# A change to a kernel

A Trainium2 kernel in raw Bass. Each change is traced through the code before it is run; then its result is given, and at the end why.

## The inputs

The reference program's inputs, by name, type and shape:

~~~text
x: float32 [16, 128, 256]
ctx_512: float32 [16, 128, 64]
L0_attn_conv_w: float32 [8192, 1, 4]
L0_attn_w_qkv: float32 [256, 8192]
L0_attn_w_z: float32 [256, 4096]
L0_attn_w_b: float32 [256, 32]
L0_attn_w_a: float32 [256, 32]
L0_attn_w_out: float32 [4096, 256]
L0_attn_dt_bias: float32 [32]
L0_attn_A_log: float32 [32]
L0_attn_norm_w: float32 [128]
L0_ffn_Wr: float32 [256, 7]
L0_ffn_br: float32 [7]
L0_ffn_gate_bias: float32 [7]
L0_ffn_Wup: float32 [7, 256, 256]
L0_ffn_bup: float32 [7, 256]
L0_ffn_Wgate: float32 [7, 256, 256]
L0_ffn_bgate: float32 [7, 256]
L0_ffn_Wdown: float32 [7, 256, 256]
L0_ffn_bdown: float32 [7, 256]
L0_ffn_Wsu: float32 [256, 256]
L0_ffn_bsu: float32 [256]
L0_ffn_Wsg: float32 [256, 256]
L0_ffn_bsg: float32 [256]
L0_ffn_Wsd: float32 [256, 256]
L0_ffn_bsd: float32 [256]
~~~

## The kernel

This version passes the check below. Parts that the changes do not touch are left out, as marked.

~~~python
import concourse.bass as bass
from concourse import mybir
from contextlib import ExitStack
B, S, H = 16, 128, 256
HV, HK = 32, 16
NSTEP = 4 * HK
LAG3, LAG4 = 8, 9
EARLY = 5
SLOTS = 9
RING = 12
NT = NSTEP + LAG4
NEG = -1.0e30
C_ONE, C_NW, C_M2, C_MQ, C_M1, C_PH, C_MH = 0, 1, 2, 3, 7, 9, 13
C_DG, C_NK, C_R2, C_SK, C_NQ, C_SS, C_RR, C_XS = 184, 24, 32, 144, 48, 96, 112, 128
C_DT, C_AL = 144, 176
W_KQ, W_V, W_Z = 0, 512, 1024
Q_BUP, Q_BGT, Q_WR, Q_BR, Q_GB, Q_W8, Q_MK = 0, 16, 32, 48, 56, 64, 72
Q_ST, Q_AG, Q_RS = 96, 192, 224
Q_MX, Q_RC, Q_XO = 256, 288, 320
Q_G, Q_BG, Q_F1, Q_F2, Q_T, Q_S, Q_P = 576, 608, 640, 672, 704, 736, 768
Q_ST2, Q_AG2, Q_RS2 = 832, 844, 848
XB, UB, SB = 4096, 16384, 17408
INV_OPS = 39
SEMS = """ld_x ld_small ld_kq ld_v ld_z ld_wo0 ld_wo1 ld_rows0 ld_rows1 ld_ctx ld_c st_rows st_out
# ... lines 25 to 32 left out
score smax exp w_tr wt_act wt_dve pv ot_sb o_tr att ln0 pow0 ln1 pow1
x2_tr x2_T gate_mm route route_exp p_tr p_T bias_mm y_bias
up u gate g_silu glu down y_exp""".split()
PE_ORDER = ("s0 s1 s2 ua0 T1 ua1 s3 s4 s5 r2 ub0 ub1 r0 n s6 s7 ga0 ga1 r3 w0 w1 gb0 r1 w2 w3 gb1 r4 w4 da0 v0 w5 w6 "
            "da1 t0 w7 db0 db1 v1").split()
ACT_ORDER = "s0 E1 ua0 s1 ua1 s2 r2 s3 ub0 s4 ub1 s5 r0 n s6 ga0 s7 ga1 r3 w0 w1 gb0 w2 w3 gb1 w4 e0 w5 w6 w7".split()
DVE_ORDER = "s0 s1 s2 X1 s3 s4 s5 r2 s6 s7 ga0 ga1 r1 w0 w1 gb0 w2 w3 gb1 r4 w4 da0 w5 w6 x0 da1 w7 db0 db1".split()
POOL_ORDER = "X1 n".split()
def mixed_steps(order):
    for b in range(B + 5):
        e0 = 2 * (b - 5)
        for step in order:
            kind, i = step[0], int(step[-1]) if step[-1].isdigit() else 0
            if kind in "swvetx" and b < B:
                yield kind, b, i
            elif kind in "VETX" and 0 <= b - 1 < B:
                yield kind.lower(), b - 1, i
            elif kind == "n" and b + 1 < B:
                yield kind, b + 1, 0
            elif step in ("r0", "r1") and 4 <= b <= B and b % 4 == 0:
                yield step, b // 4 - 1, 0
            elif step in ("r2", "r3", "r4") and 5 <= b <= B + 1 and b % 4 == 1:
                yield step, b // 4 - 1, 0
            elif kind in "ugd" and b >= 5:
                yield kind, e0 + (step[1] == "b"), i
        if b >= 5 and e0 % 8 == 6:
            yield "f", e0 // 8, 0
def decoder_layer(nc, x, ctx_kv, conv_w, w_qkv, w_z, w_b, w_a, w_out, dt_bias, a_log, norm_w,
                  wr, br, gate_bias, wup, bup, wgate, bgate, wdown, bdown, wsu, bsu, wsg, bsg, wsd, bsd,
                  out):
    f32 = mybir.dt.float32
    f32r = mybir.dt.float32r
    ALU = mybir.AluOpType
    ACT = mybir.ActivationFunctionType
    AX = mybir.AxisListType
    st = ExitStack()
    with st:
        width = {}
        def sb(name, *dims):
            n = 1
            for d in dims:
                n *= d
            t = st.enter_context(nc.sbuf_tensor(name, [128, n], f32))
            width[name] = n
            return t
        def at(t, off, dims, p0=0, pn=128):
            w = width[t.name]
            return bass.AP(t, p0 * w + off, [[w, pn]] + [list(d) for d in dims])
        PS = [st.enter_context(nc.psum_tensor(f"ps{i}", [128, 512], f32)) for i in range(8)]
        for i in range(8):
            width[PS[i].name] = 512
        def ps(i, off=0, dims=((1, 512),), p0=0, pn=128):
            return at(PS[i], off, dims, p0, pn)
        sem = {k: st.enter_context(nc.semaphore("s_" + k)) for k in SEMS}
        sem_e = [st.enter_context(nc.semaphore(f"s_ld_e{e8}")) for e8 in range(8)]
        ld_rows = [sem["ld_rows0"], sem["ld_rows1"]]
        ld_wo = [sem["ld_wo0"], sem["ld_wo1"]]
        scratch = nc.dram_tensor("decay_rows", [HV, B, S], f32).ap()
        x_scr = nc.dram_tensor("x_blocks", [2, 4, 32, 32, 32], f32).ap()
        tt_scr = nc.dram_tensor("tt_blocks", [2, 4, 32, 32, 32], f32).ap()
        tn_scr = nc.dram_tensor("tn_blocks", [2, 4, 32, 32, 32], f32).ap()
        Y = sb("Y", B, H)
        BP = sb("BP", SLOTS, 8, 2, 128)
        TTF = sb("TTF", 8, 128)
        TA = sb("TA", 8, 64)
        U1 = sb("U1", 8, 32)
        U2 = sb("U2", 8, 64)
        WO = sb("WO", 2, 2, 256)
        EB = sb("EB", 2, 2, 4, 128)
        A1 = sb("A1", 2, 4, 128)
        A2 = sb("A2", 2, 4, 128)
        SQ = sb("SQ", 4, 2, 128)
        Q2 = sb("Q2", 4, 128)
        SZ = sb("SZ", 2, 4, 2, 128)
        DL = sb("DL", 8, 128)
        X = sb("X", 32, 32)
        TI = sb("TI", 32, 32)
        TM = sb("TM", 1024)
        UT = sb("UT", 256)
        HJ = sb("HJ", B, HV)
        CW = sb("CW", 64, 4)
        IDN = sb("IDN", 128)
        TRI = sb("TRI", 128)
        SM = sb("SM", 208)
        with ExitStack() as first:
            def sbr(name, n, dt=f32r):
                t = first.enter_context(nc.sbuf_tensor(name, [128, n], dt))
                width[name] = n
                return t
            XH, XL = sbr("XH", 4096), sbr("XL", 4096)
            WH, WL = sbr("WH", 1536), sbr("WL", 1536)
            WR = sbr("WR", 1536, f32)
            VV = sbr("VV", 1024, f32)
        KB = sb("KB", 32, 128)
        SC = sb("SC", 32, 128)
        WT = sb("WT", 32, 128)
        full = [[1, 1024]]
        idn = at(IDN, 0, [[1, 128]])
        one = at(SM, C_ONE, [[1, 1]])
        pr8 = range(8)
        def q(off, dims, p0=0, pn=128):
            return at(A1, off, dims, p0, pn)
        def kq_buf(n):
            return A2 if n < 6 and n % 2 else A1
        def z_half(m, i):
            return at(SZ, (m % 2) * 1024 + i * 512, [[1, 512]])
        def slot(n, off, dims, p0=0, pn=128):
            return at(BP, (n % SLOTS) * 2048 + off, dims, p0, pn)
        def y_row(b):
            return at(Y, b * 256, [[1, 256]])
        def x2_buf(g):
            return (A2, SZ)[g % 2]
        def u_buf(idx, off, dims):
            return at(BP, UB + off, dims) if idx % 2 == 0 else at(DL, off, dims)
        def s_buf(idx, off, dims):
            return at(SQ, off, dims) if idx % 2 == 0 else at(BP, SB + off, dims)
        def we(e8, part):
            return XB + e8 * 1536 + part * 512
        with nc.Block() as block:
# ... lines 152 to 164 left out
                def load_kq(hk):
                    if hk:
                        sp.wait_ge(sem["lo_kq"], hk)
                    for i, c in enumerate((HK * 128 + hk * 128, hk * 128)):
                        sp.dma_start(at(WR, W_KQ + i * 128, [[256, 2], [1, 128]]),
                                     w_qkv[:, c:c + 128].rearrange("(k p) n -> p k n", p=128)).then_inc(sem["ld_kq"], 16)
                def load_v(hk):
                    c = 2 * HK * 128 + 2 * hk * 128
                    if hk:
                        sp.wait_ge(sem["lo_v"], hk)
                    sp.dma_start(at(WR, W_V, [[256, 2], [1, 256]]),
                                 w_qkv[:, c:c + 256].rearrange("(k p) n -> p k n", p=128)).then_inc(sem["ld_v"], 16)
                def load_z(hk):
                    if hk:
                        sp.wait_ge(sem["lo_z"], hk)
                    else:
                        sp.wait_ge(sem["ba_ps"], 2)
                    sp.dma_start(at(WR, W_Z, [[256, 2], [1, 256]]),
                                 w_z[:, hk * 256:hk * 256 + 256].rearrange("(k p) n -> p k n", p=128)).then_inc(sem["ld_z"], 16)
                def load_wo(hk):
                    if hk >= 2:
                        sp.wait_ge(sem["out_mm"], 2 * (4 * (hk - 2) + 3) + 2)
                    sp.dma_start(at(WO, (hk % 2) * 512, [[256, 2], [1, 256]]),
                                 w_out[hk * 256:hk * 256 + 256, :].rearrange("(v p) n -> p v n", p=128)).then_inc(ld_wo[hk % 2], 16)
                def store_x(n):
                    j, g = divmod(n, 4)
                    sp.wait_ge(sem["bp"], 2 * n + 2)
                    if j >= 2:
                        sp.wait_ge(sem["ld_xb"], 16 * (j - 1))
                    for c in range(4):
                        sp.dma_start(x_scr[j % 2, c, 8 * g:8 * g + 8].rearrange("i s t -> s i t"),
                                     slot(n, 32 * c, [[256, 8], [1, 32]], 32 * c, 32)).then_inc(sem["st_x"], 16)
                def load_x(j):
                    sp.wait_ge(sem["st_x"], 256 * (j + 1))
                    if j:
                        sp.wait_ge(sem["inv"], INV_OPS * j)
                    sp.dma_start(at(X, 0, full), x_scr[j % 2].rearrange("c i s t -> (c i) (s t)")).then_inc(sem["ld_xb"], 16)
                def store_t(j):
                    sp.wait_ge(sem["inv"], INV_OPS * (j + 1))
                    if j >= 2:
                        sp.wait_ge(sem["ld_tt"], 256 * (j - 1))
                    sp.dma_start(tt_scr[j % 2].rearrange("c i s t -> (c i) (s t)"), at(TI, 0, full)).then_inc(sem["st_t"], 16)
                    sp.wait_ge(sem["tn"], j + 1)
                    if j >= 2:
                        sp.wait_ge(sem["ld_ta"], 192 * (j - 1))
                    sp.dma_start(tn_scr[j % 2].rearrange("c i s t -> (c i) (s t)"), at(TM, 0, full)).then_inc(sem["st_tn"], 16)
                def load_ta(m):
                    j, g = divmod(m, 4)
                    if g == 0:
                        sp.wait_ge(sem["st_tn"], 16 * (j + 1))
                    if m:
                        sp.wait_ge(sem["u2"], m)
                    for c, off in enumerate((0, 32, 0)):
                        sp.dma_start(at(TA, off, [[64, 8], [1, 32]], 32 * c, 32),
                                     tn_scr[j % 2, c, 8 * g:8 * g + 8].rearrange("i s t -> s i t")).then_inc(sem["ld_ta"], 16)
                def load_tt(m):
                    j, g = divmod(m, 4)
                    if g == 0:
                        sp.wait_ge(sem["st_t"], 16 * (j + 1))
                    if m:
                        sp.wait_ge(sem["d_mm"], 2 * m)
                    else:
                        sp.wait_ge(sem["zeros"], 1)
                    for c in range(4):
                        sp.dma_start(at(TTF, 32 * c, [[128, 8], [1, 32]], 32 * c, 32),
                                     tt_scr[j % 2, c, 8 * g:8 * g + 8].rearrange("i s t -> s i t")).then_inc(sem["ld_tt"], 16)
                def load_rows(n):
                    hk, g = divmod(n, 4)
                    if n >= 2:
                        sp.wait_ge(sem["bp"], 2 * (n - 2) + 2)
                    for v in range(2):
                        h = 2 * hk + v
                        sp.dma_start(at(EB, (n % 2) * 1024 + v * 512, [[1, 512]]),
                                     scratch[h:h + 1, 4 * g:4 * g + 4, :].rearrange("o b t -> o (b t)").broadcast_to([128, 512])
                                     ).then_inc(ld_rows[n % 2], 16)
# ... lines 240 to 302 left out
            def _(pool):
                cst = sem["cst"]
                def select(ap, pattern, base, cm, fill, op, then):
                    pool.wait_ge(cst, then - 1)
                    pool.affine_select(out=ap, in_=ap, compare_op=op, fill=fill, base=base, pattern=pattern,
                                       channel_multiplier=cm).then_inc(cst, 1)
                def split_lo(name, off, j):
                    pool.wait_ge(sem["hi_" + name], j + 1)
                    pool.tensor_tensor(at(WL, off, [[1, 512]]), at(WR, off, [[1, 512]]), at(WH, off, [[1, 512]]).bitcast(f32),
                                       ALU.subtract).then_inc(sem["lo_" + name], 1)
                def scale_wo(hk):
                    w = at(WO, (hk % 2) * 512, [[1, 512]])
                    pool.wait_ge(ld_wo[hk % 2], 16 * (hk // 2 + 1))
                    if hk == 0:
                        pool.wait_ge(sem["ld_small"], 96)
                    pool.tensor_scalar(w, w, at(SM, C_NW, [[1, 1]]), 1.0, ALU.mult, ALU.mult).then_inc(sem["wo_scaled"], 1)
# ... lines 319 to 331 left out
                def block_keys(b):
                    pool.wait_ge(sem["x1_T"], 2 * b + 2)
                    if b >= 2:
                        pool.wait_ge(sem["score"], 8 * (b - 1))
                    elif b == 0:
                        pool.wait_ge(sem["d_mm"], 2 * NSTEP)
                        pool.wait_ge(sem["cc"], 5)
                    for hf in range(2):
                        pool.tensor_tensor(at(KB, (b % 2) * 1024 + hf * 512, [[128, 4], [1, 128]]),
                                           at(X, 512 + (b % 2) * 256 + hf * 128, [[0, 4], [1, 128]]),
                                           q(Q_MK, [[1, 4], [0, 128]]), ALU.mult).then_inc(sem["kb"], 1)
# ... lines 343 to 424 left out
                        pool.wait_ge(sem["ld_ctx"], 16)
                        pool.tensor_copy(at(EB, 0, [[9, 128], [1, 8]]), at(TI, 0, [[8, 128], [1, 8]])).then_inc(sem["cc"], 1)
                        block_keys(0)
                for kind, a, i in mixed_steps(POOL_ORDER):
                    if kind == "n":
                        block_keys(a)
                    elif kind == "x":
# ... lines 432 to 440 left out
            def _(act):
                def split_hi(name, off, j):
                    act.wait_ge(sem["ld_" + name], (32 if name == "kq" else 16) * (j + 1))
                    if j and name == "kq":
                        act.wait_ge(sem["kq_proj"], 8 * j)
                    if j and name == "v":
                        act.wait_ge(sem["v_proj"], 8 * j)
                    if j and name == "z":
                        act.wait_ge(sem["z_mm"], 8 * j)
                    act.activation(at(WH, off, [[1, 512]]), at(WR, off, [[1, 512]]), ACT.Copy).then_inc(sem["hi_" + name], 1)
                def kq_tap3(n):
                    back = n - 2 if n < 6 else n - 1
                    if back >= 0:
                        act.wait_ge(sem["kq_mm"], 2 * back + 2)
                        act.wait_ge(sem["sq"], back + 1)
                    if n == 0:
                        act.wait_ge(sem["ld_small"], 96)
                    for i, tile in enumerate((HK + n // 4, n // 4)):
                        act.wait_ge(sem["kq_proj"], 2 * n + 1 + i)
                        act.activation(at(kq_buf(n), i * 512, [[1, 512]]), ps(i), ACT.Copy,
                                       scale=at(CW, tile * 4 + 3, [[1, 1]])).then_inc(sem["kq_tap3"], 1)
                def decay_exp(n):
                    act.wait_ge(sem["dec"], 2 * n + 2)
                    act.activation(at(EB, (n % 2) * 1024, full), at(EB, (n % 2) * 1024, full), ACT.Exp).then_inc(sem["dec_exp"], 1)
                def x1_T(b):
                    act.wait_ge(sem["x1_tr"], b + 1)
                    if b >= 2:
                        act.wait_ge(sem["score"], 8 * (b - 1))
                    if b == 0:
                        act.wait_ge(sem["inv"], INV_OPS * HK)
                    act.activation(at(X, (b % 2) * 256, [[1, 256]]), ps(4, 0, [[1, 256]]), ACT.Copy,
                                   scale=8.0 ** -0.5).then_inc(sem["x1_T"], 1)
                    if b >= 2:
                        act.wait_ge(sem["kb"], 2 * (b - 1))
                    act.activation(at(X, 512 + (b % 2) * 256, [[1, 256]]), ps(4, 256, [[1, 256]]), ACT.Copy).then_inc(sem["x1_T"], 1)
                for i in range(8):
                    act.wait_ge(sem["x_raw"], i + 1)
                    act.activation(at(XH, i * 512, [[1, 512]]), at(BP, i * 512, [[1, 512]]), ACT.Copy).then_inc(sem["x_hi"], 1)
                split_hi("kq", W_KQ, 0)
                kq_tap3(0)
# ... lines 481 to 488 left out
                for n in range(NT):
# ... lines 490 to 505 left out
                    if s3:
                        act.wait_ge(sem["t64"], m + 1)
                        act.activation(at(TA, 0, [[64, 8], [1, 32]], 32, 32), ps(6, 256, [[1, 256]], 32, 32),
                                       ACT.Copy).then_inc(sem["t64_sb"], 1)
                    if sv:
                        if vn:
# ... lines 512 to 536 left out
                            act.activation(at(DL, i * 512, [[1, 512]]), ps(4 + i), ACT.Copy).then_inc(sem["on_T"], 1)
                    if s1:
                        act.wait_ge(sem["r2"], n + 1)
                        for b in range(4):
                            act.wait_ge(sem["kq_mm"], 2 * n + 1 + b // 2)
                            act.activation(at(SQ, b * 256, [[1, 256]]), ps(2 + b // 2, (b % 2) * 256, [[1, 256]]), ACT.Copy,
                                           scale=at(SM, C_R2 + b, [[1, 1]])).then_inc(sem["kqs"], 1)
                    if s3:
                        if s4:
                            act.wait_ge(sem["out_mm"], 2 * k + 2)
                        for i in range(2):
                            act.wait_ge(sem["d_mm"], 2 * m + 1 + i)
                            act.activation(at(DL, i * 512, [[1, 512]]), ps(4 + i), ACT.Copy).then_inc(sem["delta"], 1)
                    if sv:
                        act.wait_ge(sem["v_conv"], 6 * vn + 6)
                        act.activation(at(A2, 0, full), at(A2, 0, full), ACT.Silu).then_inc(sem["v_silu"], 1)
                    if EARLY <= n and n + 1 < NSTEP:
# ... lines 554 to 571 left out
                    if m == NSTEP - 1:
                        act.wait_ge(sem["ld_ctx"], 16)
                        act.wait_ge(sem["o_mm"], 2 * (NSTEP - 7) + 2)
                        for g in range(4):
                            act.activation(at(BP, 8 * g, [[32, 128], [1, 8]]), at(TI, 0, [[8, 128], [1, 8]]),
                                           ACT.Copy).then_inc(sem["ctx_rep"], 1)
                        x1_T(0)
                for kind, a, i in mixed_steps(ACT_ORDER):
                    if kind == "s":
                        act.wait_ge(sem["smax"], 8 * a + i + 1)
                        if a:
                            act.wait_ge(sem["w_tr"], 8 * (a - 1) + i + 1)
                        for h in range(4):
                            t = act.activation(at(SC, i * 512 + h * 128, [[1, 128]]), ps(5 + i % 3, h * 128, [[1, 128]]),
                                               ACT.Exp, bias=q(Q_MX + 4 * i + h, [[1, 1]]))
                        t.then_inc(sem["exp"], 1)
                    elif kind == "w" and i % 2:
                        act.wait_ge(sem["w_tr"], 8 * a + i + 1)
                        if a:
                            act.wait_ge(sem["pv"], 2 * (a - 1) + i // 4 + 1)
                        act.activation(at(WT, i * 512, [[1, 512]]), ps(5 + i % 3), ACT.Copy).then_inc(sem["wt_act"], 1)
                    elif kind == "n":
                        x1_T(a)
                    elif kind == "e":
                        act.wait_ge(sem["pv"], 2 * a + i + 1)
                        act.activation(at(TTF, i * 512, [[1, 512]]), ps(4), ACT.Copy).then_inc(sem["ot_sb"], 1)
                    elif kind == "r0":
                        for kt in range(2):
                            act.wait_ge(sem["x2_tr"], 2 * a + kt + 1)
                            if a >= 2:
                                act.wait_ge(sem["up"], 16 * (a - 1))
                            act.activation(at(x2_buf(a), kt * 512, [[1, 512]]), ps(2 + kt), ACT.Copy).then_inc(sem["x2_T"], 1)
                    elif kind == "r2":
                        act.wait_ge(sem["route"], 22 * a + 19)
                        act.activation(q(Q_T, [[8, 4], [1, 7]]), q(Q_G, [[8, 4], [1, 7]]), ACT.Exp).then_inc(sem["route_exp"], 1)
                    elif kind == "r3":
                        act.wait_ge(sem["p_tr"], a + 1)
                        if a:
                            act.wait_ge(sem["bias_mm"], 2 * a)
                        act.activation(at(U2, 0, [[1, 512]], 0, 8), ps(2, 0, [[1, 512]], 0, 8), ACT.Copy).then_inc(sem["p_T"], 1)
                    elif kind == "u":
                        act.wait_ge(sem["up"], 2 * a + i + 1)
                        if a >= 2:
                            act.wait_ge(sem["glu"], 2 * (a - 2) + 2)
                        if a == 0:
                            act.wait_ge(sem["bias_T"], 1)
                        act.activation(u_buf(a, i * 512, [[1, 512]]), ps(i), ACT.Identity,
                                       bias=q(Q_BUP + 8 * i + a % 8, [[1, 1]])).then_inc(sem["u"], 1)
# ... lines 620 to 626 left out
            def _(dve):
                def tap(name, n, buf, tiles, s):
                    for i, tile in enumerate(tiles):
                        acc = at(buf, i * 512 + s, [[128, 4], [1, 128 - s]])
                        if s == 1:
                            dve.wait_ge(sem[name + "_tap3"], 2 * n + 1 + i)
                        else:
                            dve.wait_ge(sem[name + "_conv"], 6 * n + 2 * (s - 2) + i + 1)
                        dve.scalar_tensor_tensor(acc, ps(i, 0, [[128, 4], [1, 128 - s]]), at(CW, tile * 4 + 3 - s, [[1, 1]]), acc,
                                                 ALU.mult, ALU.add).then_inc(sem[name + "_conv"], 1)
                def kq_tap(n, s):
                    tap("kq", n, kq_buf(n), (HK + n // 4, n // 4), s)
                def v_tap(n, s):
                    tap("v", n, A2, (32 + 2 * (n // 4), 33 + 2 * (n // 4)), s)
# ... lines 641 to 711 left out
                def pump(room):
                    nonlocal spare
                    spare = min(spare, 0.0) + room * rate
                    while spare > 0 and under_way:
                        cost = next(under_way[0], 0)
                        if cost == 0:
                            under_way.pop(0)
                        spare -= cost
                def norm_x1(g):
                    dve.wait_ge(sem["y_add"], 2 * (NSTEP - 4 + g) + 2)
# ... lines 722 to 733 left out
                def apply_x1(g):
                    dve.wait_ge(sem["ln_pow"], g + 1)
                    for b in range(4 * g, 4 * g + 4):
                        dve.tensor_scalar(y_row(b), y_row(b), q(Q_AG + 2 * b, [[1, 1]]), q(Q_RS + b, [[1, 1]]),
                                          ALU.subtract, ALU.mult).then_inc(sem["x1"], 1)
                def norm_rows(b, stats, aggr, rs, ln, power):
                    dve.bn_stats(q(stats, [[1, 6]]), y_row(b)).then_inc(ln, 1)
                    dve.wait_ge(ln, 4 * b + 1)
                    dve.bn_aggr(q(aggr, [[1, 2]]), q(stats, [[1, 6]])).then_inc(ln, 1)
                    dve.wait_ge(ln, 4 * b + 2)
                    dve.tensor_scalar(q(rs, [[1, 1]]), q(aggr + 1, [[1, 1]]), 1e-5, None, ALU.add).then_inc(ln, 1)
                    dve.wait_ge(power, b + 1)
                    dve.tensor_scalar(y_row(b), y_row(b), q(aggr, [[1, 1]]), q(rs, [[1, 1]]), ALU.subtract,
                                      ALU.mult).then_inc(ln, 1)
# ... lines 748 to 796 left out
                for n in range(NT):
# ... lines 798 to 848 left out
                            dve.wait_ge(sem["kqs"], 4 * n)
                        dve.reciprocal(at(SM, C_R2, [[1, 4]]), at(SM, C_NK, [[1, 4]])).then_inc(sem["r2"], 1)
# ... lines 851 to 864 left out
                                dve.wait_ge(sem["y_add"], 2 * (k - 4) + 1 + i)
                            dve.tensor_tensor(yo, yo, ps(7 - i), ALU.add).then_inc(sem["y_add"], 1)
                    if s1:
                        dve.wait_ge(sem["kqs"], 4 * n + 4)
# ... lines 869 to 888 left out
                    if m == NSTEP - 1:
                        dve.wait_ge(sem["bias_tr"], 1)
                        dve.tensor_copy(q(0, [[1, 32]]), ps(3, 0, [[1, 32]])).then_inc(sem["bias_T"], 1)
                rt = sem["route"]
                def r(off):
                    return q(off, [[8, 4], [1, 7]])
                def rb(off):
                    return q(off, [[1, 4], [0, 7]])
                def top(f, c):
                    dve.wait_ge(rt, c)
                    dve.tensor_reduce(q(Q_S, [[1, 4]]), r(Q_BG), AX.X, ALU.max).then_inc(rt, 1)
                    dve.wait_ge(rt, c + 1)
                    dve.tensor_tensor(r(Q_T), r(Q_BG), rb(Q_S), ALU.is_equal).then_inc(rt, 1)
                    dve.wait_ge(rt, c + 2)
                    dve.tensor_tensor(r(Q_T), r(Q_T), q(Q_W8, [[0, 4], [1, 7]]), ALU.mult).then_inc(rt, 1)
                    dve.wait_ge(rt, c + 3)
                    dve.tensor_reduce(q(Q_S, [[1, 4]]), r(Q_T), AX.X, ALU.max).then_inc(rt, 1)
                    dve.wait_ge(rt, c + 4)
                    dve.tensor_tensor(r(f), r(Q_T), rb(Q_S), ALU.is_equal).then_inc(rt, 1)
                    dve.wait_ge(rt, c + 5)
                    dve.scalar_tensor_tensor(r(Q_BG), r(f), NEG, r(Q_BG), ALU.mult, ALU.add).then_inc(rt, 1)
                for kind, a, i in mixed_steps(DVE_ORDER):
                    if kind == "s":
                        dve.wait_ge(sem["score"], 8 * a + i + 1)
                        if a:
                            dve.wait_ge(sem["exp"], 8 * (a - 1) + i + 1)
                        dve.tensor_reduce(q(Q_MX + 4 * i, [[1, 4]]), ps(5 + i % 3, 0, [[128, 4], [1, 128]]), AX.X, ALU.max,
                                          negate=True).then_inc(sem["smax"], 1)
                    elif kind == "w" and i % 2 == 0:
                        dve.wait_ge(sem["w_tr"], 8 * a + i + 1)
                        if a:
                            dve.wait_ge(sem["pv"], 2 * (a - 1) + i // 4 + 1)
                        dve.tensor_copy(at(WT, i * 512, [[1, 512]]), ps(5 + i % 3)).then_inc(sem["wt_dve"], 1)
                    elif kind == "x":
                        att, rc = sem["att"], Q_RC + 16 * i
                        dve.wait_ge(sem["o_tr"], 2 * a + i + 1)
                        dve.reciprocal(q(rc, [[4, 4], [1, 4]]), ps(4, 8, [[32, 4], [128, 4]])).then_inc(att, 1)
                        dve.wait_ge(att, 5 * a + 2 * i + 1)
                        dve.tensor_tensor(q(Q_XO + 128 * i, [[32, 4], [8, 4], [1, 8]]), ps(4, 0, [[32, 4], [128, 4], [1, 8]]),
                                          q(rc, [[4, 4], [1, 4], [0, 8]]), ALU.mult).then_inc(att, 1)
                        if i:
                            dve.wait_ge(att, 5 * a + 4)
                            dve.tensor_tensor(y_row(a), y_row(a), q(Q_XO, [[1, 256]]), ALU.add).then_inc(att, 1)
                            dve.wait_ge(att, 5 * a + 5)
                            norm_rows(a, Q_ST2, Q_AG2, Q_RS2, sem["ln0"], sem["pow0"])
                    elif kind == "r1":
# ... lines 935 to 949 left out
                        dve.wait_ge(rt, c + 17)
                        dve.tensor_reduce(q(Q_S, [[1, 4]]), r(Q_G), AX.X, ALU.max).then_inc(rt, 1)
                        dve.wait_ge(rt, c + 18)
                        dve.tensor_tensor(r(Q_G), r(Q_G), rb(Q_S), ALU.subtract).then_inc(rt, 1)
                    elif kind == "r2":
                        c = 22 * a + 19
                        dve.wait_ge(sem["route_exp"], a + 1)
                        dve.tensor_reduce(q(Q_S, [[1, 4]]), r(Q_T), AX.X, ALU.add).then_inc(rt, 1)
                        dve.wait_ge(rt, c + 1)
                        dve.reciprocal(q(Q_S, [[1, 4]]), q(Q_S, [[1, 4]])).then_inc(rt, 1)
# ... lines 960 to 989 left out
            def _(pe):
                def three(out, sa, sb_, ma, mb, kt):
                    pe.matmul(out, sa, ma, start=(kt == 0), stop=False)
                    pe.matmul(out, sa, mb, start=False, stop=False)
                    return pe.matmul(out, sb_, ma, start=False, stop=(kt == 1))
                def proj(bank, off, g):
                    for kt in range(2):
                        w, xo = off + kt * 256, kt * 2048 + g * 512
                        t = three(ps(bank), at(WH, w, [[1, 128]]), at(WL, w, [[1, 128]]), at(XH, xo, [[1, 512]]),
                                  at(XL, xo, [[1, 512]]), kt)
                    return t
                def kq_proj(n):
# ... lines 1002 to 1006 left out
                    for i in range(2):
                        if vn >= 0:
                            pe.wait_ge(sem["v_conv"], 6 * vn + 5 + i)
                        elif n:
                            pe.wait_ge(sem["kq_conv"], 6 * (n - 1) + 5 + i)
# ... lines 1012 to 1015 left out
                def q_norms(n):
                    pe.wait_ge(sem["sq"], n + 1)
                    pe.wait_ge(sem["kqs"], 4 * n + 4)
                    for b in range(4):
                        t = pe.matmul(ps(3, b, [[1, 1]]), at(Q2, b * 128, [[1, 128]]), one, start=True, stop=True)
                    t.then_inc(sem["nq_mm"], 1)
                def x1_tr(b):
                    pe.wait_ge(sem["x1"], b + 1)
                    if b >= 2:
                        pe.wait_ge(sem["att"], 5 * (b - 2) + 4)
                    elif b:
                        pe.wait_ge(sem["on_T"], 2 * NSTEP - 1)
                    else:
                        pe.wait_ge(sem["delta"], 2 * NSTEP - 1)
                    for kt in range(2):
                        pe.transpose(ps(4, kt * 128, [[1, 128]]), at(Y, b * 256 + kt * 128, [[1, 128]]), idn)
                    if b == 0:
                        pe.wait_ge(sem["ctx_rep"], 4)
                    for hf in range(2):
                        t = pe.transpose(ps(4, 256 + hf * 128, [[1, 128]]), at(BP, b * 256 + hf * 128, [[1, 128]]), idn)
                    t.then_inc(sem["x1_tr"], 1)
                pe.wait_ge(sem["ld_x"], 16)
                pe.wait_ge(sem["cst"], 2)
                for kt in range(2):
                    for g in range(4):
# ... lines 1041 to 1060 left out
                for n in range(NT):
# ... lines 1062 to 1111 left out
                                pe.wait_ge(sem["v_conv"], 6 * (vn - 1) + 5 + i)
# ... lines 1113 to 1125 left out
                                pe.wait_ge(sem["kqs"], 4 * (n - 1) + 2 + b)
# ... lines 1127 to 1146 left out
                                pe.wait_ge(sem["x1_T"], 2)
# ... lines 1148 to 1153 left out
                            pe.wait_ge(sem["on_T"], 2 * k + 1 + i)
# ... lines 1155 to 1165 left out
                    if s3:
                        pe.wait_ge(sem["tt128_sb"], m + 1)
                        for i in range(2):
                            if s4:
                                pe.wait_ge(sem["on_T"], 2 * k + 1 + i)
                            else:
                                pe.wait_ge(sem["z_silu"], 2 * m + 1 + i)
# ... lines 1173 to 1180 left out
                    if s3:
                        pe.wait_ge(sem["delta"], 2 * m + 2)
                        for i in range(2):
                            if s4:
                                pe.wait_ge(sem["y_add"], 2 * k + 2 - i)
                            elif i:
                                pe.wait_ge(sem["u2_sb"], m + 1)
# ... lines 1188 to 1201 left out
                    if m == NSTEP - 1:
                        pe.wait_ge(sem["ld_c"], 144)
                        pe.wait_ge(sem["kqs"], 4 * NSTEP)
                        for c in range(4):
                            t = pe.transpose(ps(3, c * 8, [[1, 8]]), at(TM, 256 + 128 * c, [[1, 128]], 0, 8), at(IDN, 0, [[1, 8]], 0, 8))
                        t.then_inc(sem["bias_tr"], 1)
                        x1_tr(0)
                free = {0: (sem["v_conv"], 6 * NSTEP - 1), 1: (sem["v_conv"], 6 * NSTEP),
                        2: (sem["kqs"], 4 * NSTEP - 2), 3: (sem["bias_T"], 1)}
                for kind, a, i in mixed_steps(PE_ORDER):
                    if kind == "s":
                        row = 32 * (i % 4)
                        if i == 0:
                            pe.wait_ge(sem["kb"], 2 * a + 2)
                            if a:
                                pe.wait_ge(sem["wt_dve"], 4 * a)
                                pe.wait_ge(sem["wt_act"], 4 * a)
                            else:
                                pe.wait_ge(sem["on_T"], 2 * NSTEP)
                                pe.wait_ge(sem["y_add"], 2 * NSTEP)
                        elif i == 3:
                            pe.wait_ge(sem["exp"], 8 * a + 3)
                        elif i == 6:
                            pe.wait_ge(sem["exp"], 8 * a + 5)
                        pe.matmul(ps(5 + i % 3), at(X, (a % 2) * 256 + (i // 4) * 128, [[1, 128]], row, 32),
                                  at(KB, (a % 2) * 1024 + (i // 4) * 512, [[1, 512]], row, 32),
                                  start=True, stop=True).then_inc(sem["score"], 1)
                    elif kind == "w":
                        pe.wait_ge(sem["exp"], 8 * a + i + 1)
                        if i < 3:
                            pe.wait_ge(sem["exp"], 8 * a + (7, 8, 6)[i])
                        elif i % 2:
                            pe.wait_ge(sem["wt_dve"], 4 * a + (i - 3) // 2 + 1)
                        else:
                            pe.wait_ge(sem["wt_act"], 4 * a + (i - 4) // 2 + 1)
                        for h in range(4):
                            t = pe.transpose(ps(5 + i % 3, h * 128, [[1, 128]]), at(SC, i * 512 + h * 128, [[1, 128]]), idn)
                        t.then_inc(sem["w_tr"], 1)
                    elif kind == "v":
                        if i:
                            pe.wait_ge(sem["att"], 5 * a + 2)
                        elif a + 1 < B:
                            pe.wait_ge(sem["x1_T"], 2 * (a + 1) + 2)
                        else:
                            pe.wait_ge(sem["att"], 5 * (a - 1) + 4)
                        if a == 0 and i == 0:
                            pe.wait_ge(sem["cc"], 7)
                        pe.wait_ge(sem["wt_act"], 4 * a + 2 * i + 2)
                        pe.wait_ge(sem["wt_dve"], 4 * a + 2 * i + 2)
                        for r in range(4):
                            t = pe.matmul(ps(4, 0, [[1, 512]], 32 * r, 32), at(EB, a * 72 + (4 * i + r) * 9, [[1, 32]]),
                                          at(WT, (4 * i + r) * 512, [[1, 512]]), start=True, stop=True)
                        t.then_inc(sem["pv"], 1)
                    elif kind == "t":
                        pe.wait_ge(sem["ot_sb"], 2 * a + i + 1)
                        for h in range(4):
                            t = pe.transpose(ps(4, h * 128, [[1, 128]]), at(TTF, i * 512 + h * 128, [[1, 128]]), idn)
                        t.then_inc(sem["o_tr"], 1)
                    elif kind == "n":
                        x1_tr(a)
                    elif kind == "r0":
                        pe.wait_ge(sem["ln0"], 16 * a + 16)
                        for kt in range(2):
                            pe.wait_ge(*free[2 + kt])
                            for b in range(4):
                                t = pe.transpose(ps(2 + kt, b * 128, [[1, 128]]), at(Y, (4 * a + b) * 256 + kt * 128, [[1, 128]]), idn)
                            t.then_inc(sem["x2_tr"], 1)
                            free[2 + kt] = sem["x2_T"], 2 * a + kt + 1
                    elif kind == "r1":
                        pe.wait_ge(sem["x2_T"], 2 * a + 2)
                        pe.wait_ge(*free[1])
                        for b in range(4):
                            for kt in range(2):
# ... lines 1275 to 1278 left out
                    elif kind == "r3":
                        pe.wait_ge(sem["route"], 22 * a + 22)
                        pe.wait_ge(*free[2])
                        for b in range(4):
                            t = pe.transpose(ps(2, b * 128, [[1, 128]], 0, 8), q(Q_P + 32 * (a % 2) + 8 * b, [[1, 8]]), idn)
                        t.then_inc(sem["p_tr"], 1)
                        free[2] = sem["p_T"], a + 1
                    elif kind == "r4":
                        pe.wait_ge(sem["p_T"], a + 1)
                        for j in range(2):
                            pe.wait_ge(*free[2 + j])
                            for b in range(2):
                                t = pe.matmul(ps(2 + j, b * 256, [[1, 256]]), at(U2, (2 * j + b) * 128, [[1, 128]], 0, 8),
# ... lines 1292 to 1294 left out
                    elif kind == "u":
                        g, e8 = divmod(a, 8)
                        pe.wait_ge(sem["x2_T"], 2 * g + 2)
                        pe.wait_ge(sem_e[e8], 48)
                        pe.wait_ge(*free[i])
                        for kt in range(2):
                            t = pe.matmul(ps(i), at(BP, we(e8, 0) + kt * 256 + i * 128, [[1, 128]]), at(x2_buf(g), kt * 512, [[1, 512]]),
# ... lines 1302 to 1321 left out
_INS = ['x', 'ctx_512', 'L0_attn_conv_w', 'L0_attn_w_qkv', 'L0_attn_w_z', 'L0_attn_w_b', 'L0_attn_w_a',
# ... lines 1323 to 1325 left out
def kernel(**inputs):
# ... lines 1327 to 1332 left out
    for name in _INS:
        a = _np.ascontiguousarray(inputs[name])
        arrays[f"in_{name}_dram"] = a
        args.append(nc.dram_tensor(f"in_{name}_dram", a.shape, _mybir.dt.from_np(a.dtype), kind="ExternalInput").ap())
    args.append(nc.dram_tensor("out_0_dram", (16, 128, 256), _mybir.dt.float32, kind="ExternalOutput").ap())
# ... lines 1338 to 1341 left out
~~~

## The check

Each version is built for the chip and then run in the instruction-level simulator with its race detector on. The run must end, and the outputs must be finite and agree with the reference within bounds. A version can fail by a data race, a semaphore race, a deadlock, NaN or inf, wrong values, a read of memory that it has not written, or a refusal by the build. The simulator fills memory that was never written with NaN and refuses most reads of bytes that still belong to an earlier tile.

## Change 1, to the kernel above

~~~diff
--- before.py
+++ after.py
@@ -33,18 +33,23 @@
 score smax exp w_tr wt_act wt_dve pv ot_sb o_tr att ln0 pow0 ln1 pow1
 x2_tr x2_T gate_mm route route_exp p_tr p_T bias_mm y_bias
 up u gate g_silu glu down y_exp""".split()
-PE_ORDER = ("s0 s1 s2 ua0 T1 ua1 s3 s4 s5 r2 ub0 ub1 r0 n s6 s7 ga0 ga1 r3 w0 w1 gb0 r1 w2 w3 gb1 r4 w4 da0 v0 w5 w6 "
-            "da1 t0 w7 db0 db1 v1").split()
-ACT_ORDER = "s0 E1 ua0 s1 ua1 s2 r2 s3 ub0 s4 ub1 s5 r0 n s6 ga0 s7 ga1 r3 w0 w1 gb0 w2 w3 gb1 w4 e0 w5 w6 w7".split()
-DVE_ORDER = "s0 s1 s2 X1 s3 s4 s5 r2 s6 s7 ga0 ga1 r1 w0 w1 gb0 w2 w3 gb1 r4 w4 da0 w5 w6 x0 da1 w7 db0 db1".split()
-POOL_ORDER = "X1 n".split()
-def mixed_steps(order):
+RAMP = 5
+RAMP_PE = "s0 s1 s2 W6 W7 s3 s4 s5 n V1 w0 w1 T1 s6 s7 w2 w3 v0 w4 t0 w5"
+RAMP_ACT = "s0 s1 W7 s2 n s3 s4 w1 s5 s6 w3 s7 w5"
+RAMP_DVE = "s0 s1 s2 W6 s3 s4 s5 E1 w0 s6 X1 s7 w2 w4 e0 x0"
+PE_ORDER = ("s0 s1 s2 V1 ua0 ua1 s3 s4 s5 T1 r2 ub0 ub1 r0 s6 s7 n ga0 ga1 r3 w0 w1 gb0 r1 w2 w3 gb1 r4 w4 da0 v0 w5 w6 "
+            "da1 t0 w7 db0 db1")
+ACT_ORDER = "s0 ua0 s1 ua1 s2 r2 s3 ub0 s4 ub1 s5 r0 n s6 ga0 s7 ga1 r3 w1 gb0 w3 gb1 w5 w7"
+DVE_ORDER = "s0 s1 s2 E1 s3 s4 s5 X1 r2 s6 s7 ga0 ga1 r1 w0 gb0 w2 gb1 r4 w4 da0 e0 w6 da1 x0 db0 db1"
+def mixed_steps(ramp, order):
     for b in range(B + 5):
         e0 = 2 * (b - 5)
-        for step in order:
+        for step in (ramp + " w6 w7" * (b == RAMP - 1) if b < RAMP else order).split():
             kind, i = step[0], int(step[-1]) if step[-1].isdigit() else 0
             if kind in "swvetx" and b < B:
                 yield kind, b, i
+            elif kind == "W" and b:
+                yield "w", b - 1, i
             elif kind in "VETX" and 0 <= b - 1 < B:
                 yield kind.lower(), b - 1, i
             elif kind == "n" and b + 1 < B:
@@ -57,6 +62,12 @@
                 yield kind, e0 + (step[1] == "b"), i
         if b >= 5 and e0 % 8 == 6:
             yield "f", e0 // 8, 0
+def s_bank(b, i):
+    return (5, 6, 7, 1, 2, 3, 1, 2)[i] if b < RAMP else 5 + i % 3
+def w_bank(b, i):
+    return (5, 6, 7, 3, 5, 6, 3, 1)[i] if b < RAMP else 5 + i % 3
+def t_bank(b):
+    return 0 if 1 <= b <= RAMP else 4
 def decoder_layer(nc, x, ctx_kv, conv_w, w_qkv, w_z, w_b, w_a, w_out, dt_bias, a_log, norm_w,
                   wr, br, gate_bias, wup, bup, wgate, bgate, wdown, bdown, wsu, bsu, wsg, bsg, wsd, bsd,
                   out):
@@ -425,7 +436,7 @@
                         pool.wait_ge(sem["ld_ctx"], 16)
                         pool.tensor_copy(at(EB, 0, [[9, 128], [1, 8]]), at(TI, 0, [[8, 128], [1, 8]])).then_inc(sem["cc"], 1)
                         block_keys(0)
-                for kind, a, i in mixed_steps(POOL_ORDER):
+                for kind, a, i in mixed_steps("X1 n", "X1 n"):
                     if kind == "n":
                         block_keys(a)
                     elif kind == "x":
@@ -468,11 +479,11 @@
                         act.wait_ge(sem["score"], 8 * (b - 1))
                     if b == 0:
                         act.wait_ge(sem["inv"], INV_OPS * HK)
-                    act.activation(at(X, (b % 2) * 256, [[1, 256]]), ps(4, 0, [[1, 256]]), ACT.Copy,
+                    act.activation(at(X, (b % 2) * 256, [[1, 256]]), ps(t_bank(b), 0, [[1, 256]]), ACT.Copy,
                                    scale=8.0 ** -0.5).then_inc(sem["x1_T"], 1)
                     if b >= 2:
                         act.wait_ge(sem["kb"], 2 * (b - 1))
-                    act.activation(at(X, 512 + (b % 2) * 256, [[1, 256]]), ps(4, 256, [[1, 256]]), ACT.Copy).then_inc(sem["x1_T"], 1)
+                    act.activation(at(X, 512 + (b % 2) * 256, [[1, 256]]), ps(t_bank(b), 256, [[1, 256]]), ACT.Copy).then_inc(sem["x1_T"], 1)
                 for i in range(8):
                     act.wait_ge(sem["x_raw"], i + 1)
                     act.activation(at(XH, i * 512, [[1, 512]]), at(BP, i * 512, [[1, 512]]), ACT.Copy).then_inc(sem["x_hi"], 1)
@@ -576,25 +587,22 @@
                             act.activation(at(BP, 8 * g, [[32, 128], [1, 8]]), at(TI, 0, [[8, 128], [1, 8]]),
                                            ACT.Copy).then_inc(sem["ctx_rep"], 1)
                         x1_T(0)
-                for kind, a, i in mixed_steps(ACT_ORDER):
+                for kind, a, i in mixed_steps(RAMP_ACT, ACT_ORDER):
                     if kind == "s":
                         act.wait_ge(sem["smax"], 8 * a + i + 1)
                         if a:
                             act.wait_ge(sem["w_tr"], 8 * (a - 1) + i + 1)
                         for h in range(4):
-                            t = act.activation(at(SC, i * 512 + h * 128, [[1, 128]]), ps(5 + i % 3, h * 128, [[1, 128]]),
+                            t = act.activation(at(SC, i * 512 + h * 128, [[1, 128]]), ps(s_bank(a, i), h * 128, [[1, 128]]),
                                                ACT.Exp, bias=q(Q_MX + 4 * i + h, [[1, 1]]))
                         t.then_inc(sem["exp"], 1)
                     elif kind == "w" and i % 2:
                         act.wait_ge(sem["w_tr"], 8 * a + i + 1)
                         if a:
                             act.wait_ge(sem["pv"], 2 * (a - 1) + i // 4 + 1)
-                        act.activation(at(WT, i * 512, [[1, 512]]), ps(5 + i % 3), ACT.Copy).then_inc(sem["wt_act"], 1)
+                        act.activation(at(WT, i * 512, [[1, 512]]), ps(w_bank(a, i)), ACT.Copy).then_inc(sem["wt_act"], 1)
                     elif kind == "n":
                         x1_T(a)
-                    elif kind == "e":
-                        act.wait_ge(sem["pv"], 2 * a + i + 1)
-                        act.activation(at(TTF, i * 512, [[1, 512]]), ps(4), ACT.Copy).then_inc(sem["ot_sb"], 1)
                     elif kind == "r0":
                         for kt in range(2):
                             act.wait_ge(sem["x2_tr"], 2 * a + kt + 1)
@@ -907,18 +915,21 @@
                     dve.tensor_tensor(r(f), r(Q_T), rb(Q_S), ALU.is_equal).then_inc(rt, 1)
                     dve.wait_ge(rt, c + 5)
                     dve.scalar_tensor_tensor(r(Q_BG), r(f), NEG, r(Q_BG), ALU.mult, ALU.add).then_inc(rt, 1)
-                for kind, a, i in mixed_steps(DVE_ORDER):
+                for kind, a, i in mixed_steps(RAMP_DVE, DVE_ORDER):
                     if kind == "s":
                         dve.wait_ge(sem["score"], 8 * a + i + 1)
                         if a:
                             dve.wait_ge(sem["exp"], 8 * (a - 1) + i + 1)
-                        dve.tensor_reduce(q(Q_MX + 4 * i, [[1, 4]]), ps(5 + i % 3, 0, [[128, 4], [1, 128]]), AX.X, ALU.max,
+                        dve.tensor_reduce(q(Q_MX + 4 * i, [[1, 4]]), ps(s_bank(a, i), 0, [[128, 4], [1, 128]]), AX.X, ALU.max,
                                           negate=True).then_inc(sem["smax"], 1)
                     elif kind == "w" and i % 2 == 0:
                         dve.wait_ge(sem["w_tr"], 8 * a + i + 1)
                         if a:
                             dve.wait_ge(sem["pv"], 2 * (a - 1) + i // 4 + 1)
-                        dve.tensor_copy(at(WT, i * 512, [[1, 512]]), ps(5 + i % 3)).then_inc(sem["wt_dve"], 1)
+                        dve.tensor_copy(at(WT, i * 512, [[1, 512]]), ps(w_bank(a, i))).then_inc(sem["wt_dve"], 1)
+                    elif kind == "e":
+                        dve.wait_ge(sem["pv"], 2 * a + i + 1)
+                        dve.tensor_copy(at(TTF, i * 512, [[1, 512]]), ps(4)).then_inc(sem["ot_sb"], 1)
                     elif kind == "x":
                         att, rc = sem["att"], Q_RC + 16 * i
                         dve.wait_ge(sem["o_tr"], 2 * a + i + 1)
@@ -1019,21 +1030,24 @@
                     for b in range(4):
                         t = pe.matmul(ps(3, b, [[1, 1]]), at(Q2, b * 128, [[1, 128]]), one, start=True, stop=True)
                     t.then_inc(sem["nq_mm"], 1)
+                free = {0: (sem["v_conv"], 6 * NSTEP - 1), 1: (sem["v_conv"], 6 * NSTEP),
+                        2: (sem["kqs"], 4 * NSTEP - 2), 3: (sem["bias_T"], 1), 4: (sem["on_T"], 2 * NSTEP - 1),
+                        5: (sem["on_T"], 2 * NSTEP), 6: (sem["y_add"], 2 * NSTEP), 7: (sem["y_add"], 2 * NSTEP)}
                 def x1_tr(b):
+                    bank = t_bank(b)
                     pe.wait_ge(sem["x1"], b + 1)
-                    if b >= 2:
-                        pe.wait_ge(sem["att"], 5 * (b - 2) + 4)
-                    elif b:
-                        pe.wait_ge(sem["on_T"], 2 * NSTEP - 1)
+                    if b:
+                        pe.wait_ge(*free[bank])
                     else:
                         pe.wait_ge(sem["delta"], 2 * NSTEP - 1)
                     for kt in range(2):
-                        pe.transpose(ps(4, kt * 128, [[1, 128]]), at(Y, b * 256 + kt * 128, [[1, 128]]), idn)
+                        pe.transpose(ps(bank, kt * 128, [[1, 128]]), at(Y, b * 256 + kt * 128, [[1, 128]]), idn)
                     if b == 0:
                         pe.wait_ge(sem["ctx_rep"], 4)
                     for hf in range(2):
-                        t = pe.transpose(ps(4, 256 + hf * 128, [[1, 128]]), at(BP, b * 256 + hf * 128, [[1, 128]]), idn)
+                        t = pe.transpose(ps(bank, 256 + hf * 128, [[1, 128]]), at(BP, b * 256 + hf * 128, [[1, 128]]), idn)
                     t.then_inc(sem["x1_tr"], 1)
+                    free[bank] = sem["x1_T"], 2 * b + 2
                 pe.wait_ge(sem["ld_x"], 16)
                 pe.wait_ge(sem["cst"], 2)
                 for kt in range(2):
@@ -1206,44 +1220,28 @@
                             t = pe.transpose(ps(3, c * 8, [[1, 8]]), at(TM, 256 + 128 * c, [[1, 128]], 0, 8), at(IDN, 0, [[1, 8]], 0, 8))
                         t.then_inc(sem["bias_tr"], 1)
                         x1_tr(0)
-                free = {0: (sem["v_conv"], 6 * NSTEP - 1), 1: (sem["v_conv"], 6 * NSTEP),
-                        2: (sem["kqs"], 4 * NSTEP - 2), 3: (sem["bias_T"], 1)}
-                for kind, a, i in mixed_steps(PE_ORDER):
+                for kind, a, i in mixed_steps(RAMP_PE, PE_ORDER):
                     if kind == "s":
                         row = 32 * (i % 4)
                         if i == 0:
                             pe.wait_ge(sem["kb"], 2 * a + 2)
-                            if a:
-                                pe.wait_ge(sem["wt_dve"], 4 * a)
-                                pe.wait_ge(sem["wt_act"], 4 * a)
-                            else:
-                                pe.wait_ge(sem["on_T"], 2 * NSTEP)
-                                pe.wait_ge(sem["y_add"], 2 * NSTEP)
-                        elif i == 3:
-                            pe.wait_ge(sem["exp"], 8 * a + 3)
-                        elif i == 6:
-                            pe.wait_ge(sem["exp"], 8 * a + 5)
-                        pe.matmul(ps(5 + i % 3), at(X, (a % 2) * 256 + (i // 4) * 128, [[1, 128]], row, 32),
+                        if i % 3 == 0:
+                            for j in range(i, min(i + 3, 8)):
+                                pe.wait_ge(*free[s_bank(a, j)])
+                        pe.matmul(ps(s_bank(a, i)), at(X, (a % 2) * 256 + (i // 4) * 128, [[1, 128]], row, 32),
                                   at(KB, (a % 2) * 1024 + (i // 4) * 512, [[1, 512]], row, 32),
                                   start=True, stop=True).then_inc(sem["score"], 1)
+                        free[s_bank(a, i)] = sem["exp"], 8 * a + i + 1
                     elif kind == "w":
+                        bank = w_bank(a, i)
                         pe.wait_ge(sem["exp"], 8 * a + i + 1)
-                        if i < 3:
-                            pe.wait_ge(sem["exp"], 8 * a + (7, 8, 6)[i])
-                        elif i % 2:
-                            pe.wait_ge(sem["wt_dve"], 4 * a + (i - 3) // 2 + 1)
-                        else:
-                            pe.wait_ge(sem["wt_act"], 4 * a + (i - 4) // 2 + 1)
+                        pe.wait_ge(*free[bank])
                         for h in range(4):
-                            t = pe.transpose(ps(5 + i % 3, h * 128, [[1, 128]]), at(SC, i * 512 + h * 128, [[1, 128]]), idn)
+                            t = pe.transpose(ps(bank, h * 128, [[1, 128]]), at(SC, i * 512 + h * 128, [[1, 128]]), idn)
                         t.then_inc(sem["w_tr"], 1)
+                        free[bank] = sem["wt_act" if i % 2 else "wt_dve"], 4 * a + i // 2 + 1
                     elif kind == "v":
-                        if i:
-                            pe.wait_ge(sem["att"], 5 * a + 2)
-                        elif a + 1 < B:
-                            pe.wait_ge(sem["x1_T"], 2 * (a + 1) + 2)
-                        else:
-                            pe.wait_ge(sem["att"], 5 * (a - 1) + 4)
+                        pe.wait_ge(*free[4])
                         if a == 0 and i == 0:
                             pe.wait_ge(sem["cc"], 7)
                         pe.wait_ge(sem["wt_act"], 4 * a + 2 * i + 2)
@@ -1257,6 +1255,7 @@
                         for h in range(4):
                             t = pe.transpose(ps(4, h * 128, [[1, 128]]), at(TTF, i * 512 + h * 128, [[1, 128]]), idn)
                         t.then_inc(sem["o_tr"], 1)
+                        free[4] = sem["att"], 5 * a + 2 * i + 2
                     elif kind == "n":
                         x1_tr(a)
                     elif kind == "r0":
~~~

### Trace

1. Hunks in order.
 - Orders: `RAMP = 5`, three `RAMP_*` strings and new steady orders. `mixed_steps(ramp, order)` picks the ramp string for b < 5, appends " w6 w7" at b = 4, and adds kind "W".
 - Helpers: `s_bank`, `w_bank` (banks 1, 2, 3, 5, 6, 7 in the ramp) and `t_bank` (bank 0 for blocks 1 to 5, else 4).
 - Pool: the order "X1 n" is passed for both arguments.
 - ACT: `x1_T` reads `t_bank(b)`, the exp and `wt_act` copies read the new banks, and kind "e" is removed.
 - DVE: smax and `wt_dve` use the new banks; "e" (PSUM bank 4 to `TTF`, `ot_sb`) is added.
 - PE: `free` moves ahead of `x1_tr` and covers banks 0 to 7. Steps s, w, v and `x1_tr` wait on `free`, and s, w, t and `x1_tr` set it.

2. Parsing of the step list. `ramp + " w6 w7" * (b == RAMP - 1) if b < RAMP else order` groups as (ramp + suffix) if b < 5 else order, and the `.split()` is on the bracket. Rounds 0 to 3 are the ramp, round 4 is the ramp plus w6 w7, and rounds 5 to 20 are the steady order. On Pool, round 4 also yields kind "w", which the printed branches for "n" and "x" do not take; the rest of that chain is left out.

3. Is each w emitted once per block? Block 0: w0..w5 in round 0, W6 W7 in round 1. Block 4: w0..w5, then w6 w7 by suffix. Round 5 has no capital W, and block 5 runs w0..w7. The `w_tr` values stay 8a + i + 1. On ACT, w1, w3, w5, W7 give `wt_act` 4a+1..4a+4; on DVE, w0, w2, w4, W6 do the same for `wt_dve`. The counts agree with `4 * a + i // 2 + 1`.

4. Do the ramp banks have a cycle? Round 1 is a middle trip.
 - s0 s1 s2 need banks 5, 6, 7: their last users are w4(0), w5(0) and w2(0), all drained by round 0 steps of DVE and ACT.
 - W6(0) takes bank 3 after `wt_act` 2 (w3). W7(0) takes bank 1 after exp of s6(0). ACT runs s0 s1 W7 and DVE s0 s1 s2 W6, neither needing s3.
 - s3 waits for banks 1, 2, 3: `wt_act` 4, exp of s7(0), `wt_dve` 4. All are reachable.
 - n: `x1_tr(2)` on bank 0 waits `x1_T` 4, done in round 0. V1(0) waits `att` 2, from x0(0) of round 0, and then `wt_act`/`wt_dve` 4.
 - DVE E1 follows s5 and needs V1; PE issues V1 before T1. T1 needs E1; X1 follows s6, and PE issues s6 after T1. No ring forms.
 - w2 bank 7 waits exp of s2, and w3 bank 3 waits exp of s5. v0(1) waits `att` 4, from X1(0). DVE w2 w4 e0 matches PE v0 w4 t0.
 Round 1 therefore completes, and rounds 2 to 4 repeat it.

5. Is bank 4 ordered by the replaced waits? Removed from "v": `x1_T` of the next block, and `att` waits. `free[4]` starts at `x1_T` 2 after `x1_tr(0)`, then becomes `att` 5a+2 after t0 and 5a+4 after t1. v0(0) waits the first, V1 the second. `x1_tr(6)`, in round 5, uses bank 4 and would wait `att` 24, which X1(4) produces. This part holds.

6. New DVE "e": `tensor_copy` from PSUM to SBUF fp32 is legal, since VectorE reads PSUM. `TTF` half i was last read by t_i(a−1). PE issued that before v_i(a), whose `pv` the copy awaits; the Trainium skill (TensorE) states that matmuls complete in program order, and transposes are matmuls. Overwriting is ordered.

7. Which steps were lost from the old orders in rounds 0 to 4? The old strings held r0, r1, r2, r3, r4, u, g and d in every round, filtered by b. The filter lines lie between the first two hunks and are unchanged: `elif step in ("r0", "r1") and 4 <= b <= B and b % 4 == 0: yield step, b // 4 - 1, 0`. With B = 16 they fire at b = 4, 8, 12, 16, giving groups 0, 1, 2, 3. Steps r2 to r4 fire at b = 5, 9, 13, 17, and u, g, d from b = 5. So the only one of these firing in a ramp round is r0/r1 of group 0, at b = 4.

8. Does round 4 hold r0 or r1? `b < RAMP` is 4 < 5, so the ramp string plus " w6 w7" is used. `RAMP_PE`, `RAMP_ACT` and `RAMP_DVE` contain no r0 and no r1. Group 0 is never emitted on any engine; the first r0 is at b = 8 with a = 1.

9. Who needs group 0? Round 5 on PE: `s0 s1 s2 V1 ua0`. "ua0" yields ("u", 0, 0), as e0 = 0. The code does `g, e8 = divmod(a, 8)` and `pe.wait_ge(sem["x2_T"], 2 * g + 2)`, that is `x2_T` >= 2. The printed increment of `x2_T` is in ACT's "r0", after `x2_tr`, and `x2_tr` is incremented in PE's "r0". PE's next r0 stands in round 8, behind this wait in its own stream. ACT's next r0 is in round 8 as well.

10. Could ACT get past to supply it? ACT in round 5 is `s0 ua0`: `act.wait_ge(sem["up"], 1)`, which PE never increments. Even with that passed, ACT's r0(1) needs `x2_tr` >= 3, which PE never issues. DVE runs s0 s1 s2 E1 and then waits `score` for s3(5), which PE has not issued. Pool goes on to the next keys and stops on `x1_T`. All four wait for ever. Loads on the sync queue cannot raise `x2_T`.

11. Does something earlier break? `u_buf`, `x2_buf` and the experts are untouched before round 5. Bank 0 in the ramp first waits `v_conv` 6·64−1, bank 1 `v_conv` 384, bank 2 `kqs` 254, bank 3 `bias_T` 1, banks 5 to 7 `on_T` or `y_add` 128. Each covers the last reader named by the previous version for that bank. No race appears in the printed ramp lines.

12. Weighing: the ramp hand-offs close through `free`, but the missing r0/r1 of group 0 is certain on every schedule. PE is expected to stop at ua0 of round 5 on `x2_T` >= 2, with ACT on `up` and DVE on `score`. The forecast is a deadlock.

Verdict before the run: it deadlocks (chance of passing: 3 in 100).

### Result

The version deadlocked.

~~~text
DeadlockException: Deadlock detected!
simulate(): machine quiescent with 6 timeline(s) still parked — deadlock:
  Core 0: ACT waits for PE, PE waits for ACT.
  Core 0: ACT is stuck at I-8046 (EventSemaphore, just before kernel.py:626): s_up (Sem223) is 0 and must be >= 1. PE I-28914 (Matmult, kernel.py:1300) would add 1, but comes 2 instructions after I-28912, where PE is stuck; 63 more instructions would add to it.
  Core 0: PE is stuck at I-28912 (EventSemaphore, just before kernel.py:1300): s_x2_T (Sem215) is 0 and must be >= 2. ACT I-8353 (Activation, kernel.py:611) would add 1, but comes 242 instructions after I-8046, where ACT is stuck; 5 more instructions would add to it.
  Core 0: PL is stuck at I-3146 (TensorTensor, kernel.py:444): s_ln0 (Sem210) is 16 and must be >= 19. DVE I-14820 (BNStats, kernel.py:748) would add 1, but comes 9 instructions after I-14805, where DVE is stuck; 47 more instructions would add to it.
  Core 0: DVE is stuck at I-14805 (EventSemaphore, just before kernel.py:923): s_score (Sem200) is 43 and must be >= 44. PE I-28923 (Matmult, kernel.py:1231) would add 1, but comes 7 instructions after I-28912, where PE is stuck; 84 more instructions would add to it.
  Core 0: SP is stuck at I-1569 (DMACopy, kernel.py:311): s_ln1 (Sem212) is 0 and must be >= 4. DVE I-15188 (BNStats, kernel.py:748) would add 1, but comes 223 instructions after I-14805, where DVE is stuck; 63 more instructions would add to it.
~~~

## Trying a fix

Steps 8 and 9 found it: PE parks on `s_x2_T` 0 of 2, ACT on `s_up` 0 of 1. A repair must emit group 0's `r0` and `r1` in round 4; the existing filter keeps ramp-string entries silent in rounds 0 to 3.

~~~diff
--- before.py
+++ after.py
@@ -35,7 +35,7 @@
 up u gate g_silu glu down y_exp""".split()
 RAMP = 5
-RAMP_PE = "s0 s1 s2 W6 W7 s3 s4 s5 n V1 w0 w1 T1 s6 s7 w2 w3 v0 w4 t0 w5"
-RAMP_ACT = "s0 s1 W7 s2 n s3 s4 w1 s5 s6 w3 s7 w5"
-RAMP_DVE = "s0 s1 s2 W6 s3 s4 s5 E1 w0 s6 X1 s7 w2 w4 e0 x0"
+RAMP_PE = "s0 s1 s2 W6 W7 s3 s4 s5 n V1 w0 w1 T1 s6 s7 w2 w3 v0 w4 t0 w5 r0 r1"
+RAMP_ACT = "s0 s1 W7 s2 n s3 s4 w1 s5 s6 w3 s7 w5 r0"
+RAMP_DVE = "s0 s1 s2 W6 s3 s4 s5 E1 w0 s6 X1 s7 w2 w4 e0 x0 r1"
 PE_ORDER = ("s0 s1 s2 V1 ua0 ua1 s3 s4 s5 T1 r2 ub0 ub1 r0 s6 s7 n ga0 ga1 r3 w0 w1 gb0 r1 w2 w3 gb1 r4 w4 da0 v0 w5 w6 "
             "da1 t0 w7 db0 db1")
~~~

In round 4, X1(3) brings `ln0` to 16 before PE's `r0`; ACT's `r0` then raises `x2_T` to 2, which releases PE's `r1` and later `ua0`. Banks 2, 3 and 1 pass through `free`. The new risk is w7(4) taking bank 1 right after `r1`, whose left-out tail likely updates `free[1]`. Rounds from 5 on have not run yet and could hide a second fault, though the printed orders close. Chance of passing: 85 in 100.

The patched version passed the check.

The pass confirms that group 0's `r0` and `r1` were what the ramp lacked; the patch cures the fault and keeps the ramp. `w6` and `w7` of block 4 now queue behind them. "Must" is too strong for round 4: the filter as it stands fires there, but `r0` of group 0 has only to stand ahead of `ua0` in the PE and ACT queues. "Rounds from 5 on have not run yet" is too strong: `s_score` at 43 counts three scores of block 5. The tail of `r1` was guessed; the patched version was not run on a chip.

## Why change 1 failed

The deciding rule is read from the code and the message: each queue meets its waits in program order, so an increment that stands behind its own queue's stop cannot release another queue. Before the change, each engine used its one order string in every round, and that string held its share of `r0` and `r1`, so the filter alone chose the rounds. After it, round 4 takes the ramp strings, which hold neither. A chip would hang on the same two waits (not run), since both semaphores read 0 and the message names the first increment of each behind the stop of its own queue. It counts six increments of `x2_T`, which are two for each of groups 1 to 3 and none for group 0.

The trace in hindsight. The verdict was right, and by the real cause. Steps 7 to 9 decided it, and the message bears out the `x2_T` and `up` waits of steps 9 and 10.

Step 10 is false in one place: Pool "stops on `x1_T`". Pool stopped on `s_ln0`, in its "x" work for block 4, which wants 4·4 + 3 = 19; that branch's lines are left out.

The results settle that rounds 0 to 4 run without a ring, as step 4 argued for rounds 1 to 4. The patched version keeps those bank hand-offs, except that `w6` of block 4 now takes bank 3 after `r0`, and `w7` takes bank 1 after `r1`. Step 2 left Pool's unused "w" to unseen lines; Pool went past it into round 5.

To carry over. When one step list is split into a start-up list and a steady list under the same round filter, check for every filtered step which rounds fire it, and that the list used in each of those rounds contains it on every engine that has work for that step.
